# A change to a kernel

A Trainium2 kernel in Tile. Each change is traced through the code before it is run; then its result is given, and at the end why.

## The inputs

From the reference program:

~~~python
kernel_name = 'mk_adj_preln_d2_adj_512_f156f6'
def setup_inputs(seed: int = 0):
    np.random.seed(seed)
    _w = jnp.asarray
    def _rec_inputs():
        import jax
        import jax.numpy as jnp
        _gk = jax.random.key(seed)
        x = -0.0001117 + 0.9999 * jax.random.normal(jax.random.fold_in(_gk, 1), (64, 256, 512), jnp.float32)
        _w = (1.0 + jnp.arange(256, dtype=jnp.float32)) ** -0.5
        _w = _w / _w.mean()
        _pij = jnp.clip(0.0625 * _w[:, None] * _w[None, :], 0.0, 1.0)
        _a = jax.random.uniform(jax.random.fold_in(_gk, 2), (256, 256)) < _pij
        adj = _a.astype(jnp.int32)
        return x, adj
    x, adj = _rec_inputs()
    def _L0_gnn_setup():
        import jax, jax.numpy as jnp
        import numpy as np
        B, N, F, F1 = (1024, 75, 512, 256)
        NEG = -1000000000.0
        ALPHA = 0.2
        key = jax.random.key(seed)
        k1, k2, k3, k4 = jax.random.split(key, 4)
        X = jax.random.normal(k1, (B, N, F), dtype=jnp.float32)
        A = jax.random.randint(k2, (N, N), 0, 2, dtype=jnp.int32)
        W = jax.random.normal(k3, (F, F1), dtype=jnp.float32) * (1.0 / np.sqrt(F))
        a = jax.random.normal(k4, (2, F1, 1), dtype=jnp.float32) * (1.0 / np.sqrt(F1))
        return {'X': X, 'A': A, 'W': W, 'a': a}
    _L0_gnn_all = _L0_gnn_setup()
    _L0_gnn_in = {k: v for k, v in _L0_gnn_all.items() if k in ('W', 'a', )}
    del _L0_gnn_all
    def _L1_gnn_setup():
        import jax, jax.numpy as jnp
        import numpy as np
        D_MODEL = 512
        NUM_HEADS = 8
        D_HEAD = D_MODEL // NUM_HEADS
        B, N = (4, 2048)
        key = jax.random.key(seed)
        ks = jax.random.split(key, 10)
        s = 1.0 / np.sqrt(D_MODEL)
        inp = {'h': jax.random.normal(ks[0], (B, N, D_MODEL), dtype=jnp.float32), 'adj': jax.random.randint(ks[1], (N, N), 0, 2, dtype=jnp.int32), 'Wq': jax.random.uniform(ks[2], (D_MODEL, D_MODEL), jnp.float32, -s, s), 'bq': jax.random.uniform(ks[3], (D_MODEL,), jnp.float32, -s, s), 'Wk': jax.random.uniform(ks[4], (D_MODEL, D_MODEL), jnp.float32, -s, s), 'bk': jax.random.uniform(ks[5], (D_MODEL,), jnp.float32, -s, s), 'Wv': jax.random.uniform(ks[6], (D_MODEL, D_MODEL), jnp.float32, -s, s), 'bv': jax.random.uniform(ks[7], (D_MODEL,), jnp.float32, -s, s), 'Wo': jax.random.uniform(ks[8], (D_MODEL, D_MODEL), jnp.float32, -s, s), 'bo': jax.random.uniform(ks[9], (D_MODEL,), jnp.float32, -s, s)}
        return inp
    _L1_gnn_all = _L1_gnn_setup()
    _L1_gnn_in = {k: v for k, v in _L1_gnn_all.items() if k in ('Wq', 'bq', 'Wk', 'bk', 'Wv', 'bv', 'Wo', 'bo', )}
    del _L1_gnn_all
    return {
        "x": x,
        "adj": adj,
        "L0_gnn_W": _L0_gnn_in["W"],
        "L0_gnn_a": _L0_gnn_in["a"],
        "L1_gnn_Wq": _L1_gnn_in["Wq"],
        "L1_gnn_bq": _L1_gnn_in["bq"],
        "L1_gnn_Wk": _L1_gnn_in["Wk"],
        "L1_gnn_bk": _L1_gnn_in["bk"],
        "L1_gnn_Wv": _L1_gnn_in["Wv"],
        "L1_gnn_bv": _L1_gnn_in["bv"],
        "L1_gnn_Wo": _L1_gnn_in["Wo"],
        "L1_gnn_bo": _L1_gnn_in["bo"],
    }
~~~

## The kernel

This version passes the check below. Parts that the changes do not touch are left out, as marked.

~~~python
from contextlib import ExitStack
import concourse.bass as bass
import concourse.tile as tile
from concourse import mybir
from concourse.masks import make_identity
from concourse._compat import with_exitstack
F32 = mybir.dt.float32
I32 = mybir.dt.int32
AF = mybir.ActivationFunctionType
ALU = mybir.AluOpType
AX = mybir.AxisListType
P = 128
EPS = 1e-5
ALPHA = 0.2
NEG = -1000000000.0
MASKED = -1e30
LARGEST_SCORE = 64.0
LARGEST_VALUE = 1e6
class Remembers:
    def __init__(self, engine):
        self.engine, self.last = engine, None
    def __getattr__(self, operation):
        def call(*args, **kwargs):
            instruction = getattr(self.engine, operation)(*args, **kwargs)
            self.last = instruction.ins.name
            return instruction
        return call
def two_gnn_layers(tc, *args):
    nc = tc.nc
    with tc.tile_pool(name="verdict", bufs=1) as pool:
        wrong = pool.tile([1, 1], I32, name="wrong")
        bounded(tc, *args, wrong)
        again = nc.values_load(wrong[0:1, 0:1], min_val=0, max_val=1)
        with tc.If(again > 0):
            tc.strict_bb_all_engine_barrier()
            any_inputs(tc, *args)
# ... lines 37 to 54 left out
):
    nc = tc.nc
    vector, scalar, gpsimd = (Remembers(e) for e in (nc.vector, nc.scalar, nc.gpsimd))
    B, N, D = x.shape
    F1 = w0.shape[1]
    DH = 64
    HP = D // P
    NT = N // P
    GB = 2
    GT = GB * NT
    TOK = GB * N
    NG = B // GB
    QH = 4
    NQ = D // DH // QH
    S = 32
    scale = 1.0 / DH**0.5
    const = ctx.enter_context(tc.tile_pool(name="const", bufs=1))
    big = ctx.enter_context(tc.tile_pool(name="big", bufs=2))
    att = ctx.enter_context(tc.tile_pool(name="att", bufs=2))
    small = ctx.enter_context(tc.tile_pool(name="small", bufs=6))
    psum = ctx.enter_context(tc.tile_pool(name="psum", bufs=1, space=bass.MemoryType.PSUM))
    dram = ctx.enter_context(tc.tile_pool(name="dram", bufs=2, space=bass.MemoryType.DRAM))
    def mm(name):
        return psum.tile([P, 512], F32, tag="turn", name=name, bufs=5)
    def held_bank(n, name):
        return psum.tile([P, 512], F32, tag=f"held{n}", name=name, bufs=1)
    def after(instruction, name):
        tc.add_manual_dep(
            instruction.ins, name,
            mybir.DependencyInfo(mybir.DependencyClass.NoSync, mybir.DependencyReason.DATA),
            reason="the engine's order",
        )
    def not_sooner(engine, operation, *args, **kwargs):
        last = engine.last
        after(getattr(engine, operation)(*args, **kwargs), last)
    before = []
    def in_order(instruction):
        if before:
            after(instruction, before.pop())
        before.append(instruction.ins.name)
    def matmul(*args, **kwargs):
        in_order(nc.tensor.matmul(*args, **kwargs))
    def transpose(*args):
        in_order(nc.tensor.transpose(*args))
    xg = x.rearrange("(g b) (t p) d -> g b p t d", b=GB, p=P)
    og = out.rearrange("(g b) (t p) d -> g b p t d", b=GB, p=P)
    xs = {}
    def load(g, b):
        xs[g, b] = big.tile([P, NT, D], F32, tag="x", name=f"x{g}_{b}", bufs=7)
        nc.sync.dma_start(xs[g, b], xg[g, b])
    load(0, 0)
    load(0, 1)
    ident = const.tile([P, P], F32, name="ident")
    make_identity(nc, ident)
    w0_sb = const.tile([P, HP, F1 + 2], F32, name="w0_sb")
    nc.sync.dma_start(w0_sb[:, :, 2:], w0.rearrange("(c p) o -> p c o", p=P))
    maskT = const.tile([P, NT, N], F32, name="maskT")
    bad = const.tile([P, 2, NT], F32, name="bad")
    adj_i = att.tile([P, NT, N], I32, tag="e", name="adj_i")
    nc.sync.dma_start(adj_i, adj.rearrange("(t p) k -> p t k", p=P))
    a_b = att.tile([P, 2, F1], F32, tag="xn", name="a_b")
# ... lines 116 to 118 left out
    prod = att.tile([P, F1], F32, tag="r", name="prod", bufs=1)
    for c in range(HP):
        for s in range(2):
            vector.scalar_tensor_tensor(
                prod, w0_sb[:, c, 2:], 1.0, a_b[:, s, :], op0=ALU.mult, op1=ALU.mult,
                accum_out=w0_sb[:, c, s : s + 1],
            )
    edge = att.tile([P, NT, N], F32, tag="e", name="edge")
    vector.tensor_scalar(edge, adj_i, 0.0, None, op0=ALU.not_equal)
    pt = mm("pt_mask").rearrange("p (k q) -> p k q", k=NT)
    for kb in range(NT):
        for t in range(NT):
# ... lines 131 to 138 left out
    for g in (1, 2):
        for b in range(GB):
            load(g, b)
    W11, W12, W21, W22, T2, T3, T4 = range(7)
    T1 = W12
    w_sb = {}
    for name, src in (("q", wqT), ("k", wkT), ("v", wvT)):
        w_sb[name] = const.tile([P, 2, 7, D // 2], F32, name=f"w{name}_sb")
# ... lines 147 to 151 left out
    w_sb["o"] = const.tile([P, 2, 7, D // 2], F32, name="wo_sb")
    bv_col = const.tile([P, 2, 2], F32, name="bv_col")
    rows = woT.rearrange("(q j h d) o -> j h d q o", j=QH, h=2, d=S)
    bv_rows = bv.rearrange("(q j h d) -> j h d q", j=QH, h=2, d=S)
    for j in range(QH):
        for half in range(2):
            nc.sync.dma_start(w_sb["o"][j * S : (j + 1) * S, half, :4, :], rows[j, half])
            nc.sync.dma_start(bv_col[j * S : (j + 1) * S, half, :], bv_rows[j, half])
    bcol = {}
    for name, src in (("q", bq), ("k", bk)):
        bcol[name] = const.tile([P, HP], F32, name=f"b{name}_sb")
        nc.sync.dma_start(bcol[name], src.rearrange("(c p) -> p c", p=P))
    b_out = const.tile([P, D], F32, name="b_out")
# ... lines 165 to 167 left out
    rexp = const.tile([P, NT], F32, name="rexp")
    gpsimd.memset(rexp, -0.5)
    ones = const.tile([P, P], F32, name="ones")
    gpsimd.memset(ones, 1.0)
    def weight_sums(name):
        w = w_sb[name]
        not_sooner(vector, "tensor_sub", w[:, :, T3, :], w[:, :, W22, :], w[:, :, W12, :])
        vector.tensor_sub(w[:, :, T1, :], w[:, :, W12, :], w[:, :, W11, :])
        vector.tensor_sub(w[:, :, T2, :], w[:, :, W22, :], w[:, :, T1, :])
        vector.tensor_sub(w[:, :, T4, :], w[:, :, W21, :], w[:, :, T2, :])
    def last_bias():
        pb = mm("pb")
        b = att.tile([P, 2, 2, P], F32, tag="kept", name="bv_wide")
        for q in range(NQ):
            for half in range(2):
                gpsimd.tensor_scalar(
                    b[:, half, q, :], ones, bv_col[:, half, q : q + 1], None, op0=ALU.mult
                )
                matmul(
                    pb, b[:, half, q, :], w_sb["o"][:, half, 2 * q : 2 * q + 2, :],
                    start=(q == 0 and half == 0), stop=(q == NQ - 1 and half == 1),
                )
        vector.tensor_add(b_out, pb, b_out)
    def judge():
        part = const.tile([P, 10], F32, name="part")
        vector.memset(part, 0.0)
        room = att.tile([P, 2 * HP + 1, P], F32, tag="p", name="room", bufs=1)
        heads = room[:, 2 * HP, :]
# ... lines 196 to 199 left out
        def bank(name):
            return mm(name).rearrange("p (h o) -> p h o", h=HP)
        for n, name in enumerate(("q", "k")):
            gram = bank(f"gram_{name}")
            for hp in range(HP):
# ... lines 205 to 209 left out
            vector.tensor_mul(
                power[name], gram, heads[:, None, :].to_broadcast([P, HP, P])
            )
            yield
        for i in range(3):
            for n, name in enumerate(("q", "k")):
                square = bank(f"square_{name}{i}")
                for hp in range(HP):
                    a = power[name][:, hp, :]
                    matmul(square[:, hp, :], a, a, start=True, stop=True)
                if i < 2:
                    vector.tensor_copy(power[name], square)
                else:
                    scalar.activation(
                        power[name], square, AF.Square, accum_out=part[:, 8 + n : 9 + n]
                    )
                yield
        def squares(col, *srcs):
            sums = small.tile([P, HP], F32, tag="sums", name=f"sums{col}", bufs=2)
            for i, src in enumerate(srcs):
                to = mm(f"squares{col}_{i}")[:, : src.free_size()]
                if len(src.shape) == 3:
                    to = to.rearrange("p (a b) -> p a b", a=src.shape[1])
                scalar.activation(to, src, AF.Square, accum_out=sums[:, i : i + 1])
            vector.reduce_sum(part[:, col : col + 1], sums[:, : len(srcs)], axis=AX.X)
        squares(3, *[w_sb["v"][:, :, i, :] for i in range(HP)])
        yield
        for i in range(2):
            squares(i, w0_sb[:, :, i])
        squares(2, *[w0_sb[:, c, 2:] for c in range(HP)])
        squares(4, bcol["q"])
        squares(5, bcol["k"])
        squares(6, bv_col)
        vector.reduce_max(part[:, 7:8], bad.rearrange("p a t -> p (a t)"), axis=AX.X)
        yield
        total = mm("total")[:, :10]
        matmul(total, ones, part, start=True, stop=True)
        norm = const.tile([P, 10], F32, name="norm")
        vector.tensor_scalar(norm, total, 1e-30, None, op0=ALU.add)
        power = const.tile([P, 10], F32, name="power")
        gpsimd.memset(power, 0.5)
        gpsimd.memset(power[:, 7:8], 1.0)
        gpsimd.memset(power[:, 8:10], 1.0 / 32)
        gpsimd.tensor_tensor(norm, norm, power, op=ALU.pow)
        yield
        root = float(D) ** 0.5
        test = const.tile([P, 5], F32, name="test")
        side = const.tile([P, 2], F32, name="side")
        vector.tensor_add(test[:, 0:1], norm[:, 0:1], norm[:, 1:2])
        vector.tensor_scalar(
            test[:, 0:1], test[:, 0:1], root / LARGEST_SCORE, None, op0=ALU.mult
        )
        vector.tensor_scalar(side, norm[:, 8:10], root, None, op0=ALU.mult)
        vector.tensor_add(side, side, norm[:, 4:6])
        vector.tensor_mul(test[:, 1:2], side[:, 0:1], side[:, 1:2])
        vector.tensor_scalar(
            test[:, 1:2], test[:, 1:2], scale / LARGEST_SCORE, None, op0=ALU.mult
        )
        vector.tensor_scalar(
            test[:, 2:3], norm[:, 2:3], root / LARGEST_VALUE, None, op0=ALU.mult
        )
        vector.scalar_tensor_tensor(
            test[:, 3:4], norm[:, 3:4], root, norm[:, 6:7], op0=ALU.mult, op1=ALU.add
        )
        vector.tensor_scalar(
            test[:, 3:4], test[:, 3:4], 1.0 / LARGEST_VALUE, None, op0=ALU.mult
        )
        vector.tensor_scalar(test[:, 4:5], norm[:, 7:8], 2.0, None, op0=ALU.mult)
        vector.tensor_scalar(test, test, 1.0, None, op0=ALU.is_le)
        held = const.tile([P, 1], F32, name="held")
        vector.tensor_reduce(held, test, axis=AX.X, op=ALU.min)
        vector.tensor_scalar(wrong, held[0:1, :], -1.0, 1.0, op0=ALU.mult, op1=ALU.add)
        yield
    GAP = "gap"
    def stats(mv, src, t, name):
        st = small.tile([P, 6], F32, tag="st", name=f"st{name}_{t}")
        if vector.last:
            not_sooner(vector, "bn_stats", st, src[t])
        else:
            vector.bn_stats(st, src[t])
        vector.bn_aggr(mv[:, t, :], st)
    def norm_T(src, mv, name, by_pe):
        xn, turned = {}, {}
        def norm(b):
            tiles = slice(b * NT, (b + 1) * NT)
            ve = small.tile([P, NT], F32, tag="ve", name=f"ve{name}_{b}")
            vector.tensor_scalar(ve, mv[:, tiles, 1], EPS, None, op0=ALU.add)
            rstd = small.tile([P, NT], F32, tag="rstd", name=f"rstd{name}_{b}")
            gpsimd.tensor_tensor(rstd, ve, rexp, op=ALU.pow)
            for t in range(NT):
                r = b * NT + t
                xn[r] = att.tile([P, D], F32, tag="xn", name=f"xn{name}_{r}", bufs=2)
                not_sooner(
                    vector, "tensor_scalar", xn[r], src[r], mv[:, r, 0:1], rstd[:, t : t + 1],
                    op0=ALU.subtract, op1=ALU.mult,
                )
        def turn(b):
            tiles = range(b * NT, (b + 1) * NT)
            if by_pe:
                for t in tiles:
                    turned[t] = mm(f"pt{name}_{t}").rearrange("p (c n) -> p c n", c=HP)
                    for c in range(HP):
                        transpose(turned[t][:, c, :], xn[t][:, c * P : (c + 1) * P], ident)
                return
            J = P // S
            xt = att.tile([P, J, HP, NT, S], F32, tag="xt", name=f"xt{name}_{b}")
            moved = att.tile([P, J, HP, NT, S], F32, tag="moved", name=f"moved{name}_{b}")
            passed = dram.tile([P, J, HP * NT * S], F32, tag="passed", name=f"passed{name}_{b}")
            for t in tiles:
                not_sooner(
                    vector, "transpose",
                    xt[:, :, :, t % NT, :], xn[t].rearrange("p (c j a) -> p j c a", j=J, a=S),
                )
                turned[t] = moved[:, :, :, t % NT, :].rearrange("p i c n -> p c i n")
            nc.sync.dma_start(passed, xt.rearrange("p j c t n -> p j (c t n)"))
            for j in range(J):
                nc.sync.dma_start(
                    moved[j * S : (j + 1) * S].rearrange("a i c t n -> a i (c t n)"),
                    passed.rearrange("(i a) j e -> j a i e", a=S)[j],
                )
        def put(b, dst):
            for t in range(NT):
                to = dst[:, :, t * P : (t + 1) * P]
                if not by_pe:
                    to = to.rearrange("p c (i n) -> p c i n", n=S)
                if by_pe:
                    scalar.activation(to, turned[b * NT + t], AF.Relu)
                else:
                    not_sooner(scalar, "activation", to, turned[b * NT + t], AF.Relu)
        return norm, turn, put
    def operand_sums(engine, quads, sums):
        a11, a12, a21, a22 = quads
        not_sooner(engine, "tensor_add", sums[:, 0], a21, a22)
        engine.tensor_sub(sums[:, 1], sums[:, 0], a11)
        engine.tensor_sub(sums[:, 2], a11, a21)
        engine.tensor_sub(sums[:, 3], a12, sums[:, 1])
    def seven(quads, sums):
        a11, a12, _, a22 = quads
        s1, s2, s3, s4 = (sums[:, i] for i in range(4))
        return {
            1: (a11, W11), 2: (a12, W21), 3: (s4, W22), 4: (a22, T4),
            5: (s1, T1), 6: (s2, T2), 7: (s3, T3),
        }
    operands = {}
    def first_layer(g):
        by_pe = g == 0
        xt = [xs[g, b][:, t, :] for b in range(GB) for t in range(NT)]
        mv = small.tile([P, GT, 2], F32, tag="mv", name=f"mv0_{g}")
        for t in range(GT):
            stats(mv, xt, t, f"0_{g}")
        norm, turn, put = norm_T(xt, mv, f"0_{g}", by_pe)
        H = big.tile([P, GT, F1 + 3], F32, tag="H", name=f"H_{g}", bufs=1)
        gpsimd.memset(H[:, :, F1 + 2 :], 1.0)
        hT = [
            big.tile([P, HP, N], F32, tag="hT0", name=f"hT0_{g}_{b}", bufs=1) for b in range(GB)
        ]
        norm(0)
        yield GAP
        turn(0)
        norm(1)
        yield GAP
        turn(1)
        yield GAP
        yield GAP
        put(0, hT[0])
        yield GAP
        for r in range(GT):
            b, t = divmod(r, NT)
            ph = mm(f"ph_{g}_{r}")[:, : F1 + 2]
            for c in range(HP):
                matmul(
                    ph, hT[b][:, c, t * P : (t + 1) * P], w0_sb[:, c, :],
                    start=(c == 0), stop=(c == HP - 1),
                )
            scalar.copy(H[:, r, : F1 + 2], ph)
            gpsimd.tensor_add(xt[r][:, F1:], H[:, r, 2 : F1 + 2], xt[r][:, F1:])
            if r == NT - 1:
                put(1, hT[1])
            yield
        pn = mm(f"pn_{g}")
        for t in range(GT):
            transpose(pn[:, t * P : (t + 1) * P], H[:, t, 0:1].to_broadcast([P, P]), ident)
        pT = {}
        for b in range(GB):
            e = att.tile([P, NT, N], F32, tag="e", name=f"e_{g}_{b}")
# ... lines 395 to 398 left out
                )
            vector.scalar_tensor_tensor(e, e, ALPHA, e, op0=ALU.mult, op1=ALU.max)
            scalar.activation(e, e, AF.Exp)
            vector.tensor_mul(e, e, maskT)
            pT[b] = e
        yield
        yield GAP
        mv = small.tile([P, GT, 2], F32, tag="mv", name=f"mv1_{g}")
        norm, turn, put = norm_T(xt, mv, f"1_{g}", by_pe)
        for r in range(GT):
            b, t = divmod(r, NT)
            po = mm(f"po_{g}_{r}")[:, : F1 + 1]
            for kb in range(NT):
                matmul(
                    po, pT[b][:, kb, t * P : (t + 1) * P], H[:, b * NT + kb, 2:],
                    start=(kb == 0), stop=(kb == NT - 1),
                )
            ri = small.tile([P, 1], F32, tag="ri", name=f"ri_{g}_{r}")
            vector.reciprocal(ri, po[:, F1:])
            vector.scalar_tensor_tensor(
                xt[r][:, :F1], po[:, :F1], ri, xt[r][:, :F1], op0=ALU.mult, op1=ALU.add
            )
            stats(mv, xt, r, f"1_{g}")
            if r == 2:
                norm(0)
            elif r == 3:
                turn(0)
            yield
        hT = big.tile([P, HP, TOK], F32, tag="hT1", name=f"hT1_{g}")
        norm(1)
        yield GAP
        turn(1)
        yield GAP
        put(0, hT[:, :, :N])
        yield GAP
        put(1, hT[:, :, N:])
        sums = big.tile([P, 4, 2, N], F32, tag="sums", name=f"sums_{g}", bufs=1)
        quads = [
            hT[:, 2 * c : 2 * c + 2, r * N : (r + 1) * N] for r in range(2) for c in range(2)
        ]
        operand_sums(gpsimd, quads, sums)
        operands[g] = seven(quads, sums)
        yield
    def residual(g):
        for b in range(GB):
            for t in range(NT):
                xt = xs[g, b][:, t, :]
                gpsimd.tensor_add(xt, xt, b_out)
    places = [f"place{i}" for i in range(8)]
    def place(shape, name):
        tag = places.pop(0)
        return big.tile(shape, F32, tag=tag, name=name, bufs=1), tag
    qkv = {}
    turn = [0]
    def project(g):
        ops = operands.pop(g)
        for name in ("q", "k", "v"):
            shape = [P, NT, D] if name == "v" else [P, HP, N]
            dst = {}
            for b in range(GB):
                dst[b], tag = place(shape, f"{name}_{g}_{b}")
                qkv[name, g, b] = dst[b], tag
            turn[0] = 1 - turn[0]
            def blocks(bank):
                return bank.rearrange("p (o n) -> p o n", o=2)
            def product(out, i, start):
                a, w = ops[i][0], w_sb[name][:, :, ops[i][1], :]
                for o in range(2):
                    cols = slice(o * P, (o + 1) * P)
                    for c in range(2):
                        of, by = (a[:, c, cols], w[:, c, :]) if name == "v" else (w[:, c, cols], a[:, c, :])
                        matmul(
                            out[:, o, :], of, by, start=start and o == c == 0, stop=o == c == 1,
                            skip_group_check=True,
                        )
            def part(b, half):
                if name == "v":
                    return dst[b][:, :, half * D // 2 : (half + 1) * D // 2]
                return dst[b][:, 2 * half : 2 * half + 2, :]
            def take(to, bank, half):
                if name == "v":
                    scalar.copy(to, bank)
                    return
                for o in range(2):
                    i = 2 * half + o
                    scalar.activation(
                        to[:, o, :], bank[:, o, :], AF.Identity,
                        bias=bcol[name][:, i : i + 1], scale=1.0,
                    )
            def kept(bank, half, i):
                s = att.tile([P, 2, N], F32, tag="kept", name=f"kept{i}_{name}_{g}")
                take(s, bank, half)
                return s
            first = blocks(held_bank(turn[0], f"p{name}1_{g}"))
            product(first, 1, True)
            p1 = kept(first, 0, 0)
            yield
            second = blocks(mm(f"p{name}2_{g}"))
            product(second, 2, True)
            vector.tensor_add(part(0, 0), second, p1)
            yield
            product(first, 6, False)
            p16 = kept(first, 0, 1)
            yield
            second = blocks(held_bank(1 - turn[0], f"p{name}7_{g}"))
            product(second, 7, True)
            p7 = kept(second, 1, 2)
            yield
            product(first, 5, False)
            vector.tensor_add(part(1, 1), first, p7)
            yield
            product(second, 4, False)
            vector.tensor_add(part(1, 0), second, p16)
            yield
            product(first, 3, False)
            take(part(0, 1), first, 1)
            yield
    def scores(g, b, quad):
        (q, q_tag), (k, k_tag) = (qkv[name, g, b] for name in "qk")
        name = f"{g}_{b}_{quad}"
        p = att.tile([P, QH, NT, N], F32, tag="p", name=f"p_{name}", bufs=1)
        ps = att.tile([P, QH, N], F32, tag="ps", name=f"ps_{name}", bufs=1)
        for i in range(QH // 2):
            hp = quad * QH // 2 + i
            sc = [mm(f"sc_{name}_{2 * i + j}").rearrange("p (k n) -> p k n", k=NT) for j in range(2)]
            for kb in range(NT):
                for j in range(2):
                    rows = slice(j * DH, (j + 1) * DH)
                    matmul(
                        sc[j][:, kb, :], k[rows, hp, kb * P : (kb + 1) * P], q[rows, hp, :],
                        start=True, stop=True,
                    )
            pair = p[:, 2 * i : 2 * i + 2]
            for j in range(2):
                scalar.activation(pair[:, j], sc[j], AF.Exp, scale=scale)
            vector.tensor_mul(pair, pair, maskT[:, None, :, :].to_broadcast([P, 2, NT, N]))
            gpsimd.tensor_add(ps[:, 2 * i : 2 * i + 2, :], pair[:, :, 0, :], pair[:, :, 1, :])
        if quad == NQ - 1:
            places.extend((q_tag, k_tag))
        return p, ps
    oTs = {}
    def weigh(g, b, quad, p, ps):
        v, v_tag = qkv["v", g, b]
        name = f"{g}_{b}_{quad}"
        if quad == 0:
            oTs[g, b] = big.tile([P, HP, N], F32, tag="oT", name=f"oT_{g}_{b}", bufs=1)
        oT = oTs[g, b] if quad == 0 else oTs.pop((g, b))
        pr = mm(f"pr_{name}").rearrange("p (h n) -> p h n", h=2)
        for half in range(2):
            for kb in range(NT):
                for j in range(QH):
                    c0 = (quad * QH + j) * DH + half * S
                    matmul(
                        pr[j * S : (j + 1) * S, half, :], v[:, kb, c0 : c0 + S], p[:, j, kb, :],
                        start=(kb == 0), stop=(kb == NT - 1),
                    )
        total = held_bank(2, f"total_{name}")[:, :N]
        for j in range(QH):
            matmul(
                total[j * S : (j + 1) * S, :], ones[:, :S], ps[:, j, :], start=True, stop=True
            )
        r = att.tile([P, N], F32, tag="r", name=f"r_{name}", bufs=1)
        vector.reciprocal(r, total)
        vector.tensor_mul(
            oT[:, 2 * quad : 2 * quad + 2, :], pr, r[:, None, :].to_broadcast([P, 2, N])
        )
        if quad == NQ - 1:
            places.append(v_tag)
            quads = [
                oT[:, 2 * c : 2 * c + 2, r * P : (r + 1) * P] for r in range(2) for c in range(2)
            ]
            sums = big.tile([P, 4, 2, P], F32, tag="o_sums", name=f"o_sums_{g}_{b}", bufs=1)
            operand_sums(vector, quads, sums)
            operands["o", g, b] = seven(quads, sums)
    def outputs(g, b):
        xt, ops = xs[g, b], operands.pop(("o", g, b))
        def product(out, i, start):
            a, w = ops[i]
            for c in range(2):
                matmul(
                    out, a[:, c, :], w_sb["o"][:, c, w, :],
                    start=start and c == 0, stop=(c == 1), skip_group_check=True,
                )
        def add(t, half, out):
            to = xt[:, t, half * D // 2 : (half + 1) * D // 2]
            vector.tensor_add(to, out, to)
        first = held_bank(2, f"py1_{g}_{b}")[:, : D // 2]
        product(first, 1, True)
        add(0, 0, first)
        yield
        second = mm(f"py2_{g}_{b}")[:, : D // 2]
        product(second, 2, True)
        add(0, 0, second)
        yield
        product(first, 6, False)
        add(1, 0, first)
        yield
        second = mm(f"py7_{g}_{b}")[:, : D // 2]
        product(second, 7, True)
        add(1, 1, second)
        yield
        product(first, 5, False)
        add(1, 1, first)
        yield
        product(second, 4, False)
        add(1, 0, second)
        yield
        product(first, 3, False)
        add(0, 1, first)
        nc.sync.dma_start(og[g, b], xt)
        yield
    none = iter(())
    def run(part):
        for _ in part:
            pass
    verdict = judge()
    for piece, _ in enumerate(first_layer(0)):
        if piece == 9:
            next(verdict)
        if piece == 14:
            last_bias()
            next(verdict)
        if piece == 16:
            weight_sums("q")
    residual(0)
    short = first_layer(1) if NG > 1 else none
    for i, _ in enumerate(project(0)):
        if i in (1, 8, 15):
            weight_sums("kvo"[i // 7])
        next(short, None)
        next(verdict, None)
    run(verdict)
    run(short)
    steps = ("uosuoosuosoosuos", "uusususususu", "uosoosuosoosuos", "uusususususu")
    waiting, late = None, none
    for g in range(NG):
        projected = project(g + 1) if g + 1 < NG else none
        short = first_layer(g + 2) if g + 2 < NG else none
        for step, parts in enumerate(steps):
            b, quad = divmod(step, NQ)
            if waiting is not None:
                weigh(*waiting)
                if waiting[2] == NQ - 1:
                    late = outputs(*waiting[:2])
            waiting = (g, b, quad, *scores(g, b, quad))
            if step == 1 and g + 1 < NG:
                residual(g + 1)
            if step % 2 and g + 3 < NG:
                load(g + 3, b)
            for part in parts:
                if part == "u":
                    next(projected, None)
                elif part == "o":
                    next(late, None)
                else:
                    next(short, None)
        run(projected)
        run(short)
    weigh(*waiting)
    run(outputs(*waiting[:2]))
@with_exitstack
def any_inputs(
    ctx: ExitStack,
    tc: tile.TileContext,
# ... lines 663 to 675 left out
):
    nc = tc.nc
    B, N, D = x.shape
    F1 = w0.shape[1]
    DH = 64
    HP = D // P
    NT = N // P
    GB = 2
    GT = GB * NT
    TOK = GB * N
    NG = B // GB
    scale = 1.0 / DH**0.5
    const = ctx.enter_context(tc.tile_pool(name="any_const", bufs=1))
    setup = ctx.enter_context(tc.tile_pool(name="any_setup", bufs=1))
    big = ctx.enter_context(tc.tile_pool(name="any_big", bufs=1))
    att = ctx.enter_context(tc.tile_pool(name="any_att", bufs=3))
    small = ctx.enter_context(tc.tile_pool(name="any_small", bufs=6))
    psum = ctx.enter_context(tc.tile_pool(name="any_psum", bufs=1, space=bass.MemoryType.PSUM))
    def ps(name, tag, bufs):
        return psum.tile([P, 512], F32, tag=tag, name=name, bufs=bufs)
    xg = x.rearrange("(g b) (t p) d -> g p (b t) d", b=GB, p=P)
    og = out.rearrange("(g b) (t p) d -> g p (b t) d", b=GB, p=P)
    def load(g):
        t = big.tile([P, GT, D], F32, tag="x", name="x")
        nc.sync.dma_start(t, xg[bass.ds(g, 1)].rearrange("g p t d -> p (g t) d"))
        return t
    ident = const.tile([P, P], F32, name="ident")
    make_identity(nc, ident)
    adj_i = setup.tile([P, NT, N], I32, name="adj_i")
    nc.sync.dma_start(adj_i, adj.rearrange("(t p) k -> p t k", p=P))
    w0_sb = const.tile([P, HP, F1 + 2], F32, name="w0_sb")
    nc.sync.dma_start(w0_sb[:, :, :F1], w0.rearrange("(c p) o -> p c o", p=P))
    a_b = setup.tile([P, 2, F1], F32, name="a_b")
    nc.sync.dma_start(
# ... lines 710 to 712 left out
    for name, src in (("q", wqT), ("k", wkT), ("v", wvT), ("o", woT)):
        w_sb[name] = const.tile([P, HP, D], F32, name=f"w{name}_sb")
        nc.sync.dma_start(w_sb[name], src.rearrange("(c p) o -> p c o", p=P))
    bcol = {}
    for name, src in (("q", bq), ("k", bk)):
        bcol[name] = const.tile([P, HP], F32, name=f"b{name}_sb")
        nc.sync.dma_start(bcol[name], src.rearrange("(c p) -> p c", p=P))
    brow = {}
    for name, src in (("v", bv), ("o", bo)):
        brow[name] = const.tile([P, D], F32, name=f"b{name}_sb")
# ... lines 723 to 725 left out
    neg0 = const.tile([P, NT, N], F32, name="neg0")
    nc.vector.tensor_scalar(neg0, adj_i, -1.0, 1.0, op0=ALU.mult, op1=ALU.add)
    nc.vector.tensor_scalar(neg0, neg0, NEG, None, op0=ALU.mult)
    neg1 = const.tile([P, NT, N], F32, name="neg1")
    nc.vector.tensor_scalar(neg1, adj_i, 0.0, MASKED, op0=ALU.is_equal, op1=ALU.mult)
    edge = setup.tile([P, NT, N], F32, name="edge")
    nc.vector.tensor_scalar(edge, adj_i, 0.0, None, op0=ALU.not_equal)
    has = const.tile([P, NT], F32, name="has")
    nc.vector.reduce_max(has, edge, axis=AX.X)
    has_r = const.tile([P, NT], F32, name="has_r")
    nc.vector.reciprocal(has_r, has)
    nc.vector.tensor_mul(has, has, has_r)
    prod = setup.tile([P, F1], F32, name="prod")
    for c in range(HP):
        for s in range(2):
            nc.vector.scalar_tensor_tensor(
                prod, w0_sb[:, c, :F1], 1.0, a_b[:, s, :], op0=ALU.mult, op1=ALU.mult,
                accum_out=w0_sb[:, c, F1 + s : F1 + s + 1],
            )
    rexp = const.tile([P, GT], F32, name="rexp")
    nc.gpsimd.memset(rexp, -0.5)
    def norm_T(src, g, layer, hT):
        mv = small.tile([P, GT, 2], F32, tag="mv", name=f"mv{layer}")
        for t in range(GT):
            st = small.tile([P, 6], F32, tag="st", name=f"st{layer}_{t}")
            nc.vector.bn_stats(st, src[:, t, :])
            nc.vector.bn_aggr(mv[:, t, :], st)
        ve = small.tile([P, GT], F32, tag="ve", name=f"ve{layer}")
        nc.vector.tensor_scalar(ve, mv[:, :, 1], EPS, None, op0=ALU.add)
        rstd = small.tile([P, GT], F32, tag="rstd", name=f"rstd{layer}")
        nc.gpsimd.tensor_tensor(rstd, ve, rexp, op=ALU.pow)
        yield
        xn = {}
        def normed(t):
            xn[t] = att.tile([P, D], F32, tag="xn", name=f"xn{layer}_{t}")
            nc.vector.tensor_scalar(
                xn[t], src[:, t, :], mv[:, t, 0:1], rstd[:, t : t + 1],
                op0=ALU.subtract, op1=ALU.mult,
            )
        normed(0)
        for t in range(GT):
            if t + 1 < GT:
                normed(t + 1)
            yield
            pt = ps(f"pt{layer}_{t}", "mm", 3).rearrange("p (c t) -> p c t", c=HP)
            for c in range(HP):
                nc.tensor.transpose(pt[:, c, :], xn[t][:, c * P : (c + 1) * P], ident)
            nc.scalar.activation(hT[:, :, t * P : (t + 1) * P], pt, AF.Relu)
        yield
    def transposed(p, name):
        pp = ps(f"pp_{name}", "tr", 2).rearrange("p (k q) -> p k q", k=NT)
        for kb in range(NT):
            for t in range(NT):
                nc.tensor.transpose(
                    pp[:, kb, t * P : (t + 1) * P], p[:, t, kb * P : (kb + 1) * P], ident
                )
        pT = att.tile([P, NT, N], F32, tag="pT", name=f"pT_{name}")
        nc.scalar.copy(pT, pp)
        return pT
    def exp_rows(p, mult, name):
        mx = small.tile([P, NT], F32, tag="mx", name=f"mx_{name}")
        nc.vector.reduce_max(mx, p, axis=AX.X)
        nm = small.tile([P, NT], F32, tag="nm", name=f"nm_{name}")
        nc.vector.tensor_scalar(nm, mx, -mult, None, op0=ALU.mult)
        rs = small.tile([P, NT], F32, tag="rs", name=f"rs_{name}")
# ... lines 791 to 795 left out
        ri = small.tile([P, NT], F32, tag="ri", name=f"ri_{name}")
        nc.vector.reciprocal(ri, rs)
        return ri
    def layer0(g, x1):
        xt = load(g)
        hT = big.tile([P, HP, TOK], F32, tag="hT0", name="hT0", bufs=1)
        yield from norm_T(xt, g, 0, hT)
        H = big.tile([P, GT, F1 + 2], F32, tag="H", name="H", bufs=1)
        for t in range(GT):
            ph = ps(f"ph_{t}", "mm", 3)[:, : F1 + 2]
            for c in range(HP):
                nc.tensor.matmul(
                    ph, hT[:, c, t * P : (t + 1) * P], w0_sb[:, c, :],
                    start=(c == 0), stop=(c == HP - 1),
                )
            nc.scalar.copy(H[:, t, :], ph)
            nc.vector.tensor_add(x1[:, t, F1:], H[:, t, :F1], xt[:, t, F1:])
            yield
        e, ri = {}, {}
        for b in range(GB):
            pn = ps(f"pn_{b}", "mm", 3)
            for kb in range(NT):
                nc.tensor.transpose(
# ... lines 819 to 821 left out
            e[b] = att.tile([P, NT, N], F32, tag="e", name=f"e_{b}", bufs=2)
# ... lines 823 to 835 left out
                po = ps(f"po_{b}_{t}", "mm", 3)[:, :F1]
# ... lines 837 to 846 left out
    def project(g, x1, q, k, v):
        hT = big.tile([P, HP, TOK], F32, tag="hT1", name="hT1", bufs=1)
        yield from norm_T(x1, g, 1, hT)
        nc.gpsimd.tensor_add(x1, x1, brow["o"][:, None, :].to_broadcast([P, GT, D]))
        for name, dst in (("q", q), ("k", k)):
            for o in range(HP):
                pq = ps(f"p{name}_{o}", "mm", 3)
                for c in range(HP):
                    nc.tensor.matmul(
                        pq, w_sb[name][:, c, o * P : (o + 1) * P], hT[:, c, :],
                        start=(c == 0), stop=(c == HP - 1),
                    )
                nc.vector.tensor_scalar(
                    dst[:, o, :], pq, bcol[name][:, o : o + 1], None, op0=ALU.add
                )
                yield
        for t in range(GT):
            pv = ps(f"pv_{t}", "mm", 3)
            for c in range(HP):
                nc.tensor.matmul(
                    pv, hT[:, c, t * P : (t + 1) * P], w_sb["v"][:, c, :],
                    start=(c == 0), stop=(c == HP - 1),
                )
            nc.vector.tensor_add(v[:, t, :], pv, brow["v"])
            yield
    class Group:
        def __init__(self, g):
            self.g = g
            self.x1 = big.tile([P, GT, D], F32, tag="x1", name="x1")
            self.q = big.tile([P, HP, TOK], F32, tag="q", name="q")
            self.k = big.tile([P, HP, TOK], F32, tag="k", name="k")
            self.v = big.tile([P, GT, D], F32, tag="v", name="v")
            self.p, self.pT, self.pa = {}, {}, {}
            self.work = self.before_attention()
        def before_attention(self):
            yield from layer0(self.g, self.x1)
            yield from project(self.g, self.x1, self.q, self.k, self.v)
        def advance(self, n):
            for _ in range(n):
                next(self.work, None)
        def finish(self):
            for _ in self.work:
                pass
        def scores(self, i):
            b, h = divmod(i, 2 * HP)
            hp, r0 = h // 2, (h % 2) * DH
            rows = slice(r0, r0 + DH)
            name = f"1_{b}_{h}"
            sc = ps(f"sc_{name}", "sc", 2).rearrange("p (t k) -> p t k", t=NT)
            for t in range(NT):
                nc.tensor.matmul(
                    sc[:, t, :],
                    self.q[rows, hp, b * N + t * P : b * N + (t + 1) * P],
                    self.k[rows, hp, b * N : (b + 1) * N],
                    start=True, stop=True,
                )
            p = att.tile([P, NT, N], F32, tag="p", name=f"p_{name}")
            nc.vector.tensor_add(p, sc, neg1)
            ri = exp_rows(p, scale, name)
            for t in range(NT):
                nc.vector.tensor_scalar(
                    p[:, t, :], p[:, t, :], ri[:, t : t + 1], None, op0=ALU.mult
                )
            self.p[i] = p
        def turn(self, i):
            self.pT[i] = transposed(self.p.pop(i), f"1_{i}")
        def weigh(self, i):
            b, h = divmod(i, 2 * HP)
            hp, j = divmod(h, 2)
            if i == 0:
                self.oT = big.tile([P, HP, TOK], F32, tag="oT", name="oT", bufs=1)
            if j == 0:
                self.pa = ps(f"pa_{i}", "pa", 1)[:, :N]
            pT = self.pT.pop(i)
            for kb in range(NT):
                nc.tensor.matmul(
                    self.pa[j * DH : (j + 1) * DH, :],
                    self.v[:, b * NT + kb, h * DH : (h + 1) * DH], pT[:, kb, :],
                    start=(kb == 0), stop=(kb == NT - 1),
                )
            if j == 1:
                nc.vector.tensor_copy(self.oT[:, hp, b * N : (b + 1) * N], self.pa)
        def outputs(self, b):
            for t in range(b * NT, (b + 1) * NT):
                py = ps(f"py_{t}", "mm", 3)
                for hp in range(HP):
                    nc.tensor.matmul(
                        py, self.oT[:, hp, t * P : (t + 1) * P], w_sb["o"][:, hp, :],
                        start=(hp == 0), stop=(hp == HP - 1),
                    )
                nc.vector.scalar_tensor_tensor(
                    self.x1[:, t, :], py, has[:, t % NT : t % NT + 1], self.x1[:, t, :],
                    op0=ALU.mult, op1=ALU.add,
                )
            r = slice(b * NT, (b + 1) * NT)
            nc.gpsimd.dma_start(
                og[bass.ds(self.g, 1)].rearrange("g p t d -> p (g t) d")[:, r, :],
                self.x1[:, r, :],
            )
# ... lines 946 to 955 left out
_INS = [
# ... lines 957 to 960 left out
_SWAPPED = {"L1_gnn_Wq", "L1_gnn_Wk", "L1_gnn_Wv", "L1_gnn_Wo"}
def kernel(**inputs):
# ... lines 963 to 969 left out
    for name in _INS:
# ... lines 971 to 973 left out
        args.append(nc.dram_tensor(f"in_{name}_dram", a.shape, _mybir.dt.from_np(a.dtype), kind="ExternalInput").ap())
    shape = tuple(inputs["x"].shape)
    args.append(nc.dram_tensor("out_0_dram", shape, F32, kind="ExternalOutput").ap())
# ... lines 977 to 981 left out
~~~

## The check

Each version is built for the chip and then run in the instruction-level simulator with its race detector on. The run must end, and the outputs must be finite and agree with the reference within bounds. A version can fail by a data race, a semaphore race, a deadlock, NaN or inf, wrong values, a read of memory that it has not written, or a refusal by the build. The simulator fills memory that was never written with NaN and refuses most reads of bytes that still belong to an earlier tile. Tile gives a tile its slot at its first write; tiles of one tag take their slots in the order in which the code first writes them, while other ready work may be reordered; a deadlock over slots is found when the kernel is built. The race detector takes semaphore waits and drains, with what follows from them, as order. Queue order serves between TensorE's matmuls and transposes, except in the row-tile case below; on another engine it does not order a compute instruction's write after an earlier compute instruction's read, whatever the distance. It also counts as data races, when nothing orders them, two engines on one PSUM bank and 32-partition quadrant, reads included; two matmuls from different row tiles of one tiling mode into one bank and quadrant; and two Pool instructions in which different Q7 cores both read or both write the same 16 partitions, the cores being counted from each operand's start partition. A wait on an engine's compute instruction covers its earlier compute instructions. Most reads of SBUF or PSUM bytes last written under another tensor's name are refused, padding included.

## Change 1, to the kernel above

~~~diff
--- before.py
+++ after.py
@@ -100,7 +100,7 @@
     og = out.rearrange("(g b) (t p) d -> g b p t d", b=GB, p=P)
     xs = {}
     def load(g, b):
-        xs[g, b] = big.tile([P, NT, D], F32, tag="x", name=f"x{g}_{b}", bufs=7)
+        xs[g, b] = big.tile([P, NT, D], F32, tag="x", name=f"x{g}_{b}", bufs=8)
         nc.sync.dma_start(xs[g, b], xg[g, b])
     load(0, 0)
     load(0, 1)
@@ -280,7 +280,6 @@
         vector.tensor_reduce(held, test, axis=AX.X, op=ALU.min)
         vector.tensor_scalar(wrong, held[0:1, :], -1.0, 1.0, op0=ALU.mult, op1=ALU.add)
         yield
-    GAP = "gap"
     def stats(mv, src, t, name):
         st = small.tile([P, 6], F32, tag="st", name=f"st{name}_{t}")
         if vector.last:
@@ -312,7 +311,7 @@
                         transpose(turned[t][:, c, :], xn[t][:, c * P : (c + 1) * P], ident)
                 return
             J = P // S
-            xt = att.tile([P, J, HP, NT, S], F32, tag="xt", name=f"xt{name}_{b}")
+            xt = att.tile([P, J, HP, NT, S], F32, tag="xt", name=f"xt{name}_{b}", bufs=1)
             moved = att.tile([P, J, HP, NT, S], F32, tag="moved", name=f"moved{name}_{b}")
             passed = dram.tile([P, J, HP * NT * S], F32, tag="passed", name=f"passed{name}_{b}")
             for t in tiles:
@@ -351,40 +350,36 @@
             5: (s1, T1), 6: (s2, T2), 7: (s3, T3),
         }
     operands = {}
-    def first_layer(g):
-        by_pe = g == 0
+    hT0 = {}
+    def first_norm(g):
         xt = [xs[g, b][:, t, :] for b in range(GB) for t in range(NT)]
         mv = small.tile([P, GT, 2], F32, tag="mv", name=f"mv0_{g}")
-        for t in range(GT):
-            stats(mv, xt, t, f"0_{g}")
-        norm, turn, put = norm_T(xt, mv, f"0_{g}", by_pe)
+        norm, turn, put = norm_T(xt, mv, f"0_{g}", g == 0)
+        for b in range(GB):
+            for t in range(NT):
+                stats(mv, xt, b * NT + t, f"0_{g}")
+            norm(b)
+            yield
+            turn(b)
+            yield
+        for b in range(GB):
+            hT0[g, b] = big.tile([P, HP, N], F32, tag="hT0", name=f"hT0_{g}_{b}", bufs=1)
+            put(b, hT0[g, b])
+            yield
+    def first_layer(g):
+        xt = [xs[g, b][:, t, :] for b in range(GB) for t in range(NT)]
         H = big.tile([P, GT, F1 + 3], F32, tag="H", name=f"H_{g}", bufs=1)
         gpsimd.memset(H[:, :, F1 + 2 :], 1.0)
-        hT = [
-            big.tile([P, HP, N], F32, tag="hT0", name=f"hT0_{g}_{b}", bufs=1) for b in range(GB)
-        ]
-        norm(0)
-        yield GAP
-        turn(0)
-        norm(1)
-        yield GAP
-        turn(1)
-        yield GAP
-        yield GAP
-        put(0, hT[0])
-        yield GAP
         for r in range(GT):
             b, t = divmod(r, NT)
             ph = mm(f"ph_{g}_{r}")[:, : F1 + 2]
             for c in range(HP):
                 matmul(
-                    ph, hT[b][:, c, t * P : (t + 1) * P], w0_sb[:, c, :],
+                    ph, hT0[g, b][:, c, t * P : (t + 1) * P], w0_sb[:, c, :],
                     start=(c == 0), stop=(c == HP - 1),
                 )
             scalar.copy(H[:, r, : F1 + 2], ph)
             gpsimd.tensor_add(xt[r][:, F1:], H[:, r, 2 : F1 + 2], xt[r][:, F1:])
-            if r == NT - 1:
-                put(1, hT[1])
             yield
         pn = mm(f"pn_{g}")
         for t in range(GT):
@@ -402,9 +397,9 @@
             vector.tensor_mul(e, e, maskT)
             pT[b] = e
         yield
-        yield GAP
+        yield
         mv = small.tile([P, GT, 2], F32, tag="mv", name=f"mv1_{g}")
-        norm, turn, put = norm_T(xt, mv, f"1_{g}", by_pe)
+        norm, turn, put = norm_T(xt, mv, f"1_{g}", g == 0)
         for r in range(GT):
             b, t = divmod(r, NT)
             po = mm(f"po_{g}_{r}")[:, : F1 + 1]
@@ -426,11 +421,11 @@
             yield
         hT = big.tile([P, HP, TOK], F32, tag="hT1", name=f"hT1_{g}")
         norm(1)
-        yield GAP
+        yield
         turn(1)
-        yield GAP
+        yield
         put(0, hT[:, :, :N])
-        yield GAP
+        yield
         put(1, hT[:, :, N:])
         sums = big.tile([P, 4, 2, N], F32, tag="sums", name=f"sums_{g}", bufs=1)
         quads = [
@@ -540,9 +535,13 @@
     def weigh(g, b, quad, p, ps):
         v, v_tag = qkv["v", g, b]
         name = f"{g}_{b}_{quad}"
-        if quad == 0:
-            oTs[g, b] = big.tile([P, HP, N], F32, tag="oT", name=f"oT_{g}_{b}", bufs=1)
-        oT = oTs[g, b] if quad == 0 else oTs.pop((g, b))
+        total = mm(f"total_{name}")[:, :N]
+        for j in range(QH):
+            matmul(
+                total[j * S : (j + 1) * S, :], ones[:, :S], ps[:, j, :], start=True, stop=True
+            )
+        r = att.tile([P, N], F32, tag="r", name=f"r_{name}", bufs=1)
+        vector.reciprocal(r, total)
         pr = mm(f"pr_{name}").rearrange("p (h n) -> p h n", h=2)
         for half in range(2):
             for kb in range(NT):
@@ -552,21 +551,12 @@
                         pr[j * S : (j + 1) * S, half, :], v[:, kb, c0 : c0 + S], p[:, j, kb, :],
                         start=(kb == 0), stop=(kb == NT - 1),
                     )
-        total = held_bank(2, f"total_{name}")[:, :N]
-        for j in range(QH):
-            matmul(
-                total[j * S : (j + 1) * S, :], ones[:, :S], ps[:, j, :], start=True, stop=True
-            )
-        r = att.tile([P, N], F32, tag="r", name=f"r_{name}", bufs=1)
-        vector.reciprocal(r, total)
-        vector.tensor_mul(
-            oT[:, 2 * quad : 2 * quad + 2, :], pr, r[:, None, :].to_broadcast([P, 2, N])
-        )
+        oT = big.tile([P, 2, N], F32, tag=f"oT{quad}", name=f"oT_{name}", bufs=1)
+        vector.tensor_mul(oT, pr, r[:, None, :].to_broadcast([P, 2, N]))
+        oTs[quad] = oT
         if quad == NQ - 1:
             places.append(v_tag)
-            quads = [
-                oT[:, 2 * c : 2 * c + 2, r * P : (r + 1) * P] for r in range(2) for c in range(2)
-            ]
+            quads = [oTs[c][:, :, r * P : (r + 1) * P] for r in range(2) for c in range(2)]
             sums = big.tile([P, 4, 2, P], F32, tag="o_sums", name=f"o_sums_{g}_{b}", bufs=1)
             operand_sums(vector, quads, sums)
             operands["o", g, b] = seven(quads, sums)
@@ -607,53 +597,62 @@
         add(0, 1, first)
         nc.sync.dma_start(og[g, b], xt)
         yield
-    none = iter(())
     def run(part):
         for _ in part:
             pass
     verdict = judge()
+    norms = (piece for g in range(NG) for piece in first_norm(g))
+    for _ in range(5):
+        next(norms)
     for piece, _ in enumerate(first_layer(0)):
-        if piece == 9:
+        if 1 <= piece <= 5:
+            next(norms, None)
+        if piece == 4:
             next(verdict)
-        if piece == 14:
+        elif piece == 9:
             last_bias()
             next(verdict)
-        if piece == 16:
+        elif piece == 11:
             weight_sums("q")
     residual(0)
-    short = first_layer(1) if NG > 1 else none
-    for i, _ in enumerate(project(0)):
+    products, pieces = project(0), first_layer(1) if NG > 1 else iter(())
+    for i, part in enumerate("nssnsssssssssssnsn---"):
+        next(products)
         if i in (1, 8, 15):
             weight_sums("kvo"[i // 7])
-        next(short, None)
+        if part != "-":
+            next(norms if part == "n" else pieces, None)
         next(verdict, None)
     run(verdict)
-    run(short)
-    steps = ("uosuoosuosoosuos", "uusususususu", "uosoosuosoosuos", "uusususususu")
-    waiting, late = None, none
+    steps = ("Suuunuonuonuuo", "Sssnuosuosouso", "Sususuososuos", "sSsuuousouounuonsu")
+    waiting, late = None, iter(())
     for g in range(NG):
-        projected = project(g + 1) if g + 1 < NG else none
-        short = first_layer(g + 2) if g + 2 < NG else none
+        products = project(g + 1) if g + 1 < NG else iter(())
+        pieces = first_layer(g + 2) if g + 2 < NG else iter(())
         for step, parts in enumerate(steps):
             b, quad = divmod(step, NQ)
             if waiting is not None:
                 weigh(*waiting)
                 if waiting[2] == NQ - 1:
                     late = outputs(*waiting[:2])
-            waiting = (g, b, quad, *scores(g, b, quad))
-            if step == 1 and g + 1 < NG:
-                residual(g + 1)
-            if step % 2 and g + 3 < NG:
-                load(g + 3, b)
             for part in parts:
                 if part == "u":
-                    next(projected, None)
+                    next(products, None)
                 elif part == "o":
                     next(late, None)
+                elif part == "s":
+                    next(pieces, None)
+                elif part == "n":
+                    next(norms, None)
                 else:
-                    next(short, None)
-        run(projected)
-        run(short)
+                    waiting = (g, b, quad, *scores(g, b, quad))
+            if step == 0 and g + 1 < NG:
+                residual(g + 1)
+            if step % 2 == 0 and g + 3 < NG:
+                load(g + 3, b)
+        run(products)
+        run(pieces)
+    run(late)
     weigh(*waiting)
     run(outputs(*waiting[:2]))
 @with_exitstack
~~~

### Trace

1. Hunks in order.
 - `load`: tag "x" goes from 7 to 8 slots.
 - `GAP` is dropped, and its yields become plain.
 - `xt`: tag "xt" goes from 2 slots to 1.
 - `first_layer` is split. `first_norm` does stats, norm, turn and put into tag "hT0" (1 slot), and `first_layer` reads `hT0[g, b]`.
 - `weigh`: the `total` matmuls and `reciprocal` come before `pr`; `total` moves from held2 to tag "turn"; `oT` becomes two tiles, tags "oT0" and "oT1".
 - Driver: a shared generator `norms`, new strings of pieces, `residual` after step 0, `load` after steps 0 and 2, and a final `run(late)`.

2. Space. "x" grows by 2·512·4 = 4096 bytes per partition. "xt" loses 4·4·2·32·4 = 4096. `oT` was 4·256·4 = 4096 and is now 2 × 2048. Net change is 0. PSUM remains 5 "turn" banks plus held0, held1 and held2 = 8.

3. Piece counts. `first_norm` yields 6: norm0, turn0, norm1, turn1, put0, put1. `first_layer` yields 14: 0-3 the `ph` rows, 4 `pn`/e, 5 empty, 6-9 `po` (norm0 in 8, turn0 in 9), 10 norm1, 11 turn1, 12 put0, 13 put1 and sums. `project` yields 3·7 = 21, and the string "nssnsssssssssssnsn---" has 14 s, 4 n and 3 dashes = 21, so the bare `next(products)` never runs out.

4. Does one "hT0" slot hold two halves at once? Group 0: five nexts end with put0. Pieces 0 and 1 read `hT0[0, 0]`, then piece 1 calls put1, and pieces 2 and 3 read it. Group 1: i=0 put0, i=1,2 rows 0,1, i=3 put1, i=4,5 rows 2,3. Main loop: the third n of step 0 is put0, then "Sssn" emits two rows and put1. Every put follows the previous half's last matmul, so no cycle arises.

5. Tag "xn", 2 slots, now has two interleaved users. Group 1's norms fall at pieces 2 to 5 of `first_layer(0)`, whose own norm0 is piece 8. In project(0), layer 1 uses i=10,11 and 12,13; norms for group 2 use i=15 and 17, with only put1 between. In the main loop, step 0 has norm1, turn1; step 2 ends with layer pieces 8, 9; step 3 has 10, 11, then norm0 and turn0 of g+3. No norm is emitted between another norm and its turn.

6. Tag "moved", 2 slots, held from turn to put. Group 1 holds both after piece 5, but layer 0 turns by PE. They are put at i=0 and 3, before layer 1 turns at i=11 and 13. Layer 1 puts at i=14 and 16, and group 2's turn0 is at i=17. In step 3, "sSsuuousouounuonsu": put0 is the third s, the second n (turn0 of g+3) takes the freed slot, and the last s puts the other half. At most two are live. The single "xt" slot is freed by its own DMA into `passed`, emitted in the same turn.

7. Group 0 by PE: turn0 and turn1 hold 4 of 5 "turn" banks, put0 frees 2, `ph` 0 and 1 use free ones, then put1. At layer 0 piece 9, turn0 holds 2, and `pb` and a gram bank are brief. Enough banks.

8. Tag "sums" has one slot, which looks suspicious. `sums_1` is first written at i=16, while products 7, 5 and 3 of v at i=17, 18 and 20 still read `sums_0`. Does this cycle? The blocked work is Pool's `operand_sums(gpsimd, ...)`. The later matmuls are chained only to PE instructions, and none emitted in i=17 to 20 needs `sums_1` or a later Pool result: their banks are emptied by `scalar` and `vector`, `bcol` and `w_sb` are ready, and the verdict's 12 pieces ended by i=9. The transpose at i=17 follows `vector.last`, whose Pool input `rstd` was emitted before the sums. Other ready work may go ahead, so PE finishes and the slot is freed. In the main loop the last "su" leaves only product 3 afterwards. No cycle.

9. Places. project(0) takes 6 of 8. Step 0 of g has 7 u (q takes 2, leaving 0). Step 1's S adds the q and k tags before its first u, and k takes both. The weigh at step 2 adds v's tag, S in step 3 adds two, and the first u there (the 15th) takes two, leaving 1. The next step 0 weigh adds v's tag, giving 2 again. u totals 7+3+4+7 = 21, s totals 0+5+5+4 = 14, n totals 3+1+0+2 = 6.

10. Does `oT` get overwritten before `outputs` has read it? o counts are 3, 4, 3, 4, so `outputs(g, 0)` straddles steps 2 and 3, while `weigh(g, 1, 0)` at the start of step 3 writes tag "oT0". `quads` order is r then c: a11 and a21 are `oTs[0]`, a12 and a22 are `oTs[1]`. Of the products only product 1 reads a11; the others use `oTs[1]` (2 and 4) or `o_sums`. Product 1 is the first o of step 2, so "oT0" is free. "oT1" and "o_sums" are rewritten only at quad 1, after 7 o's. The `oTs[quad] = oT` dictionary is read immediately in the quad 1 weigh.

11. held2 is now only `py1`, live over pieces 1 to 7; with `total` in "turn" it is not requested meanwhile. `py7` holds one "turn" bank for three pieces, leaving 4 for two `sc` banks, `total` and `pr`. `total` is filled by four column tiles over all 128 partitions, K=128, one row tile, `start=True` in each quadrant; the PSUM page of the Trainium skill clears bits per bank and quadrant, so the four groups do not disturb each other. `reciprocal` writes SBUF `r`; `tensor_mul` has only `pr` from PSUM.

12. x lifetimes. Slots 7 and 8 take group 3 in g=0. `load(4, 0)` after step 0 of g=1 reuses (0,0), whose output DMA was emitted in step 3 of g=0. `load(4, 1)` after step 2 follows the seventh o of `outputs(0, 1)` in step 1. norm0 of g+3, step 3, finds both keys in `xs`. Norms of g+2 read x before layer g+2's first write of `xt[r][:, F1:]`. `residual(g + 1)` follows layer g+1, finished one loop earlier, and precedes its outputs.

13. Ends. At g=29 no load occurs and `norms` is exhausted; `next(norms, None)` accepts that. At g=31 products and pieces are empty, `late` is spent, then the last weigh and 7 output pieces run. No `GAP`, `none` or `short` use remains in the printed `bounded`. Hidden lines of first_layer and judge are not touched by the diff.

14. Weighing. Arithmetic is the same as before; slot lifetimes are what changed. The riskiest new access is the early write of "oT0" in step 3, closed by `product(first, 1, True)` being the only product that reads `oTs[0]`. Next is the blocked sums write of step 8, closed by the independent PE chain. The forecast is a pass, with slot deadlock the remaining risk.

Verdict before the run: it passes the check (chance of passing: 88 in 100).

### Result

The version passed the check. It also gave the right result on a Trainium2 chip.

## Why change 1 passed

A near version deadlocked:

~~~text
DeadlockException: Deadlock detected!
Tile x4_0_1534 (needed by I-1535, InstDMACopy from kernel.py::104) is waiting for a slot of tag 'x' of pool 'big' (bufs=8); all of that tag's slots are held by x0_0_76, x0_1_78, x1_0_114, x1_1_116, x2_0_118, x2_1_120, x3_0_966, x3_1_1232.
Tile H_3_1584 (needed by I-1585, InstMemset from kernel.py::24) is waiting for a slot of tag 'H' of pool 'big' (bufs=1); all of that tag's slots are held by H_2_1016.
Tile xn1_1_2_786 (needed by I-787, InstTensorScalarPtr from kernel.py::24) is waiting for a slot of tag 'xn' of pool 'att' (bufs=2); all of that tag's slots are held by xn0_2_0_771, xn0_2_1_773.
[cut]
~~~

From that version to this one:

~~~diff
--- before.py
+++ after.py
@@ -617,5 +617,5 @@
     residual(0)
     products, pieces = project(0), first_layer(1) if NG > 1 else iter(())
-    for i, part in enumerate("nssnssssssssnsnsss---"):
+    for i, part in enumerate("nssnsssssssssssnsn---"):
         next(products)
         if i in (1, 8, 15):
~~~

The easiest break is the two-slot "xn" tag, which two generators share: `first_norm` for group 2 and the second norm of `first_layer(1)`. The ruling order comes from the code. `xn[r] = att.tile(..., bufs=2)` is filled by `norm` and released only by the transposes in `turn`, and for every group after group 0, which turns by PE, each such transpose is issued through `not_sooner(vector, "transpose", ...)`, so it stays behind `vector.last`. A norm of one user must therefore not stand between the other user's norm and turn.

The near string has `n` at i=12 (group 2's `norm(0)`), `s` at i=13 (layer 1's `norm(1)`) and `n` at i=14 (group 2's `turn(0)`). At i=13 the slots belong to xn0_2_0 and xn0_2_1. Their transposes at i=14 are pinned behind the `tensor_scalar` that fills xn1_1_3, whose tile is written after xn1_1_2, and that one waits for those slots. The message says exactly this: xn1_1_2_786 waits, held by xn0_2_0_771 and xn0_2_1_773. The x4_0 and H_3 waits are likely downstream.

In `"nssnsssssssssssnsn---"`, layer 1 has `norm(0)` and `turn(0)` at i=10, 11 and `norm(1)` and `turn(1)` at i=12, 13. Group 2 has `norm(0)` at i=15 and `turn(0)` at i=17, with only `put(1, ...)` at i=16.

The trace in hindsight. The forecast was right. Step 5 decided it: it places the norms and turns in all three phases and ends with "No norm is emitted between another norm and its turn", the condition the near string breaks. Recounted: 14 s and 4 n, the 21 pieces of `project`, the u, s, n and o totals per step, the tag "moved" and the places all agree. Step 14 named the "oT0" write as riskiest, whereas the near run broke on "xn"; no run tests the "oT0" ordering separately. The pass settles the slot doubts about "sums" in step 8 and about PSUM banks in step 7 for the build. Step 8 leaned on partly left-out `judge` for its twelve pieces; the printed yields also give twelve.

To carry over. When interleaved generators share a slot tag and `not_sooner` pins the releasing reads behind the fills on one engine, write out the combined sequence and check that no fill by one user falls between the other's fill and its releasing read once all slots are taken.
